# A change to a kernel

A Trainium2 kernel in raw Bass for eight cores. Each change is traced through the code before it is run; then its result is given, and at the end why.

## The inputs

From the reference program:

~~~python
kernel_name = 'mk_flamingo_gated_d1_seqx_r4_6cda47'
~~~

The reference program's inputs, by name, type and shape, before any split over the cores:

~~~text
x: float32 [16, 256, 512]
ctx_2048: float32 [16, 256, 512]
g_xattn: float32 [1]
g_ffn: float32 [1]
L0_xattn_time_decay: float32 [512]
L0_xattn_time_first: float32 [512]
L0_ffn_gate_w: float32 [8, 512]
L0_ffn_wd: float32 [8, 128, 512]
L0_ffn_bd: float32 [8, 128]
L0_ffn_wu: float32 [8, 512, 128]
L0_ffn_bu: float32 [8, 512]
L0_ffn_ws_d: float32 [128, 512]
L0_ffn_bs_d: float32 [128]
L0_ffn_ws_u: float32 [512, 128]
L0_ffn_bs_u: float32 [512]
~~~

## The kernel

This version passes the check below. Parts that the changes do not touch are left out, as marked.

~~~python
import numpy as np
import concourse.bass as bass
from concourse import mybir
from contextlib import ExitStack
B, T, C = 16, 256, 512
NE, BOT = 8, 128
P = 128
CORES = 8
ROWS = B * T // CORES
NT = ROWS // P
TILES_PER_SEQ = T // P
NC = C // P
NH = NE + 1
NG, PER_G = 3, 3
GROUP_H = PER_G * BOT
GROUP = [NE + GROUP_H, GROUP_H, GROUP_H]
GROUP_AT = [0, NC * GROUP[0], NC * (GROUP[0] + GROUP[1])]
WD_COLS = NC * sum(GROUP)
SLOT = P + 1
KB = 64
SPLIT_UP = 3
EPS = 1e-5
O_ID = 0
O_TD = O_ID + P
O_TF = O_TD + NC
O_GX = O_TF + NC
O_IOTA = O_GX + 2
N_SMALL = 160
AT_X = [0] + [C + N_SMALL + C + 2 * C * (t - 1) for t in range(1, NT)]
AT_SMALL = C
AT_CTX = [C + N_SMALL] + [AT_X[t] + C for t in range(1, NT)]
ROW = C + N_SMALL + C + 2 * C * (NT - 1)
def build(nc, rows, bias_up, bias_down, w_down, w_up, out):
    F32, F32R, U32 = mybir.dt.float32, mybir.dt.float32r, mybir.dt.uint32
    ACT = mybir.ActivationFunctionType
    ALU = mybir.AluOpType
    LN_EXP, GELU_TANH = "natural_log_exp_and_others", "gelu_and_others"
    out_d = out.rearrange("(t p) c -> t p c", p=P)
    stack = ExitStack()
    with stack:
        def sb(name, shape, dt=F32):
            return stack.enter_context(nc.sbuf_tensor(name, shape, dt))
        def ps(name, shape):
            return stack.enter_context(nc.psum_tensor(name, shape, F32))
        def sem(name):
            return stack.enter_context(nc.semaphore(name))
        wd_raw = sb("wd_raw", [P, WD_COLS])
        wu_raw = sb("wu_raw", [P, NH, C])
        wd_hi = sb("wd_hi", [P, WD_COLS], F32R)
        wd_lo = sb("wd_lo", [P, WD_COLS], F32R)
        wu_hi = sb("wu_hi", [P, NH, C], F32R)
        wu_lo = sb("wu_lo", [P, NH, C], F32R)
        bu_raw = sb("bu_raw", [KB, C])
        bu = sb("bu", [P, C], F32R)
        bd_raw = sb("bd_raw", [NH, BOT])
        bd_hi, bd_lo = sb("bd_hi", [NH, BOT], F32R), sb("bd_lo", [NH, BOT], F32R)
        bd = sb("bd", [P, sum(GROUP)], F32R)
        pm = sb("pm", [P, P], F32R)
        row = sb("row", [P, ROW])
        pk = sb("pk", [P, NT, C])
        identg = sb("identg", [P, P])
        nd = sb("nd", [P, 2, NC, 2, SLOT])
        decay_row = sb("decay_row", [P, NC, 2, SLOT])
        recip = sb("recip", [P, 2, NC, P])
        normed = sb("normed", [P, C])
        n_hi = sb("n_hi", [P, NC, P], F32R)
        n_lo = sb("n_lo", [P, NC, P], F32R)
        act_h = sb("act_h", [P, NG, PER_G, BOT])
        h_all = sb("h_all", [P, NH, P])
        h_hi = sb("h_hi", [P, NH, P], F32R)
        h_lo = sb("h_lo", [P, NH, P], F32R)
        combT = sb("combT", [P, P], F32R)
        rate, decay = sb("rate", [P, NC]), sb("decay", [P, NC])
        s_old, s_new = sb("s_old", [P, NC]), sb("s_new", [P, NC])
        e2g, tg = sb("e2g", [P, 2]), sb("tg", [P, 2])
        mhalf, minus1 = sb("mhalf", [P, 1]), sb("minus1", [P, 2])
        bn1, mv1 = sb("bn1", [P, NT, 6]), sb("mv1", [P, NT, 2])
        ve1, rs1, nm1 = sb("ve1", [P, NT]), sb("rs1", [P, NT]), sb("nm1", [P, NT])
        bn2, mv2 = sb("bn2", [P, NT + 1, 6]), sb("mv2", [P, NT, 2])
        ve2, rs2 = sb("ve2", [P, NT]), sb("rs2", [P, NT])
        lg, top = sb("lg", [P, NT, NE]), sb("top", [P, NT, 8])
        topi = sb("topi", [P, NT, 8], U32)
        gap, th = sb("gap", [P, NT]), sb("th", [P, NT])
        first, both = sb("first", [P, NT, NE]), sb("both", [P, NT, 2, NE])
        share = sb("share", [P, NT, NH])
        parts = sb("parts", [P, NT, 2, KB // 2], F32R)
        front_ps = ps("front_ps", [P, NC, 2, P])
        down_ps = ps("down_ps", [P, NG, C])
        hT_ps = ps("hT_ps", [P, 2, C])
        up_ps = ps("up_ps", [P, C])
# ... lines 91 to 93 left out
        def xs(t, a=0, b=C):
            return row[:, AT_X[t] + a:AT_X[t] + b]
        def cv(t, a=0, b=C):
            return row[:, AT_CTX[t] + a:AT_CTX[t] + b]
        def x1_half(h):
            return hT_ps[:, h, 0:C // 2]
        def normT_half(h):
            return down_ps[:, NG - 1 - h, 0:C // 2]
        def wd_at(w, g, c):
            at = GROUP_AT[g] + c * GROUP[g]
            return w[:, at:at + GROUP[g]]
        def wd_pair(w, g, half):
            at, n = GROUP_AT[g] + 2 * half * GROUP[g], 2 * GROUP[g]
            return w[:, at:at + n]
        def group_bias(g):
            at = sum(GROUP[:g])
            return bd[:, at:at + GROUP[g]]
        HALVES, WHOLE = [(0, 2), (2, NC)], [(0, NC)]
        PARTS = [HALVES] + [WHOLE] * (NT - 1)
        CUTS = [HALVES] * NT
        ENDS = [WHOLE] * (NT - 1) + [HALVES]
        def count_to(of, t, part=-1):
            before = sum(len(q) for q in of[:t])
            return before + (len(of[t]) if part < 0 else part + 1)
        def parts_to(t, part=-1):
            return count_to(PARTS, t, part)
        def cuts_to(t, part=-1):
            return count_to(CUTS, t, part)
        def ends_to(t, part=-1):
            return count_to(ENDS, t, part)
        ON_ACT = [1, 2, 2, None]
        def scaled_to(t, g):
            return sum(ON_ACT[u] != h for u in range(t + 1) for h in range(NG if u < t else g + 1))
        def low_to(t, g):
            return NG * (t - SPLIT_UP) + g + 1
        x0_in, small_in, bu_in, bd_in = sem("x0_in"), sem("small_in"), sem("bu_in"), sem("bd_in")
        rows_in = [sem(f"rows_in{t}") for t in range(1, NT)]
        wd_in = [sem(f"wd_in{g}") for g in range(NG)]
        wu_in = [sem(f"wu_in{g}") for g in range(NG)]
        out_done = [sem(f"out_done{t}") for t in range(NT)]
        wd_hi_done, wd_lo_done = [sem(f"wd_hi_done{g}") for g in range(NG)], sem("wd_lo_done")
        wd_lo_pool_done, wd_neg_done, wd_sum_done = sem("wd_lo_pool_done"), sem("wd_neg_done"), sem("wd_sum_done")
        wu_hi_done, wu_lo_done = sem("wu_hi_done"), sem("wu_lo_done")
        bu_zero, bu_hi_done, bu_done = sem("bu_zero"), sem("bu_hi_done"), sem("bu_done")
        bd_zero, bd_hi_done, bd_lo_done, bd_done = sem("bd_zero"), sem("bd_hi_done"), sem("bd_lo_done"), sem("bd_done")
        pm_done, comb_zero, parts_zero = sem("pm_done"), sem("comb_zero"), sem("parts_zero")
        u_split, e2g_done, tg_step, identg_done = sem("u_split"), sem("e2g_done"), sem("tg_step"), sem("identg_done")
        decay_step, scales_done = sem("decay_step"), sem("scales_done")
        decay_row_done = [sem(f"decay_row_done{half}") for half in range(2)]
        row_zero = sem("row_zero")
        mhalf_done, minus1_done, share0_done = sem("mhalf_done"), sem("minus1_done"), sem("share0_done")
        bn1_done, mv1_done, ve1_done = sem("bn1_done"), sem("mv1_done"), sem("ve1_done")
        rs1_done, nm1_done = sem("rs1_done"), sem("nm1_done")
        nm_step, nm1_pool_done = sem("nm_step"), sem("nm1_pool_done")
        p_done, pT_half = sem("p_done"), sem("pT_half")
        pv_done, pv_pool_done, pT_done = sem("pv_done"), sem("pv_pool_done"), sem("pT_done")
        sc_done, carry_done, scan_done, nd_done = sem("sc_done"), sem("carry_done"), sem("scan_done"), sem("nd_done")
        ln_done, r0_done, dr_done, r1_done = sem("ln_done"), sem("r0_done"), sem("dr_done"), sem("r1_done")
        y_done, yT_done, x1_done, x1_act_done = sem("y_done"), sem("yT_done"), sem("x1_done"), sem("x1_act_done")
        bn2_done, mv2_done, ve2_done = sem("bn2_done"), sem("mv2_done"), sem("ve2_done")
        rs2_done = sem("rs2_done")
        norm_done, normT_done = sem("norm_done"), sem("normT_done")
        n_hi_done, n_lo_done = sem("n_hi_done"), sem("n_lo_done")
        down_done, gate_step, th_done = sem("down_done"), sem("gate_step"), sem("th_done")
        parts_step, combT_sb = sem("parts_step"), sem("combT_sb")
        gelu_done, hT_done = sem("gelu_done"), sem("hT_done")
        scale_done, scale_act_done = sem("scale_done"), sem("scale_act_done")
        h_out_done, h_lo_done = sem("h_out_done"), sem("h_lo_done")
        up_done, fin_done = sem("up_done"), sem("fin_done")
        GS = 8
        block = stack.enter_context(nc.Block())
        @block.sync
        def _(sp):
            def load_rows(t):
                at = slice(AT_X[t], AT_X[t] + 2 * C)
                sp.dma_start(row[:, at], rows[:, at]).then_inc(rows_in[t - 1], 16)
            def load_down(g):
                at = slice(GROUP_AT[g], GROUP_AT[g] + NC * GROUP[g])
                sp.dma_start(wd_raw[:, at], w_down[:, at]).then_inc(wd_in[g], 16)
            def load_up(g):
                at = slice(PER_G * g, PER_G * (g + 1))
                sp.dma_start(wu_raw[:, at, :].rearrange("p n c -> p (n c)"),
                             w_up[:, PER_G * g * C:PER_G * (g + 1) * C]).then_inc(wu_in[g], 16)
            sp.dma_start(xs(0), rows[:, 0:C]).then_inc(x0_in, 16)
            at = slice(AT_SMALL, AT_CTX[0] + C)
            sp.dma_start(row[:, at], rows[:, at]).then_inc(small_in, 16)
            load_rows(1)
# ... lines 181 to 191 left out
            for t in range(NT):
                for part, (a, b) in enumerate(ENDS[t]):
                    at = slice(a * P, b * P)
                    sp.wait_ge(fin_done, ends_to(t, part))
                    sp.dma_start(out_d[t][:, at], xs(t, a * P, b * P)).then_inc(out_done[t], 16)
            for t in range(NT):
                sp.wait_ge(out_done[t], 16 * len(ENDS[t]))
        @block.tensor
        def _(pe):
            def keep_warm(n, w=ident):
                for _ in range(n):
                    nc.tensor.matmul(up_ps[:, 0:P], w, w, start=True, stop=True)
            def front_part(t, half, k):
                for c in (2 * half, 2 * half + 1):
                    src = pk[:, t, c * P:(c + 1) * P] if k == 1 else cv(t, c * P, (c + 1) * P)
                    last = nc.tensor.transpose(front_ps[:, c, k, :], src, ident)
                return last
            def transpose_first():
                for half in range(2):
                    pe.wait_ge(p_done, half + 1)
                    front_part(0, half, 1)
                    pe.wait_ge(pv_done, half + 1)
                    front_part(0, half, 0).then_inc(pT_done, 1)
            def transpose_front(t):
                if t == 1:
                    pe.wait_ge(pv_pool_done, 1)
                else:
                    pe.wait_ge(pv_done, t + 1)
                for half in range(2):
                    pe.wait_ge(nd_done, NC * (t - 1) + 2 * half + 2)
                    front_part(t, half, 1)
                    front_part(t, half, 0).then_inc(pT_done, 1)
            def place_x0():
                pe.wait_ge(x0_in, 16)
                for h in range(2):
                    nc.tensor.matmul(x1_half(h), ident, xs(0, h * C // 2, (h + 1) * C // 2), start=True, stop=False)
            def add_y0(h):
                pe.wait_ge(identg_done, 1)
                pe.wait_ge(y_done, h + 1)
                for i in range(2):
                    last = nc.tensor.matmul(hT_ps[:, h, i * P:(i + 1) * P], nd[:, 0, 2 * h + i, 0, 0:P], identg[:, :],
                                            start=False, stop=(i == 1))
                last.then_inc(yT_done, 1)
            def transpose_y(t):
                pe.wait_ge(gelu_done, NG * (t - 1) + 2)
                for part, (a, b) in enumerate(CUTS[t]):
                    pe.wait_ge(y_done, cuts_to(t, part))
                    for c in range(a, b):
                        last = nc.tensor.transpose(down_ps[:, 1, c * P:(c + 1) * P], nd[:, t % 2, c, 0, 0:P], ident)
                last.then_inc(yT_done, 1)
            def transpose_normed0(h):
                pe.wait_ge(norm_done, h + 1)
                for i in range(2):
                    c = 2 * h + i
                    last = nc.tensor.transpose(down_ps[:, NG - 1 - h, i * P:(i + 1) * P], normed[:, c * P:(c + 1) * P],
                                               ident)
                last.then_inc(normT_done, 1)
            def transpose_normed(t):
                pe.wait_ge(norm_done, parts_to(t))
                pe.wait_ge(gelu_done, NG * (t - 1) + 3)
                for c in range(NC):
                    last = nc.tensor.transpose(down_ps[:, 2, c * P:(c + 1) * P], normed[:, c * P:(c + 1) * P], ident)
                last.then_inc(normT_done, 1)
            def add_bias(g):
                nc.tensor.matmul(down_ps[:, g, 0:GROUP[g]], pm[:, :], group_bias(g), start=False, stop=True) \
                    .then_inc(down_done, 1)
            def down_high(t, g):
                acc = down_ps[:, g, 0:GROUP[g]]
                if t >= 1:
                    pe.wait_ge(gelu_done, NG * (t - 1) + g + 1)
                if g == 0 and t >= 1:
                    pe.wait_ge(gate_step, GS * (t - 1) + 1)
                if g == 1 and t >= 1:
                    pe.wait_ge(x1_done, t)
                if g == 2 or (g == 1 and t == 0):
                    pe.wait_ge(n_lo_done, parts_to(t))
                if t == 0:
                    pe.wait_ge(wd_hi_done[g], 2)
                for c in range(NC):
                    pe.wait_ge(n_hi_done, parts_to(t, c // 2 if len(PARTS[t]) > 1 else 0))
                    nc.tensor.matmul(acc, n_hi[:, c, :], wd_at(wd_hi, g, c), start=(c == 0), stop=False)
            def down_rest(t, g):
                acc = down_ps[:, g, 0:GROUP[g]]
                pe.wait_ge(n_lo_done, parts_to(t))
                for c in range(NC):
                    nc.tensor.matmul(acc, n_lo[:, c, :], wd_at(wd_hi, g, c), start=False, stop=False)
            def down_low(t, g):
                acc = down_ps[:, g, 0:GROUP[g]]
                for c in range(NC):
                    if g == NG - 1 and c == NC // 2:
                        transpose_h(t, 0)
                    if t == 0 and g == 0 and c == 0:
                        pe.wait_ge(wd_lo_pool_done, 1)
                    elif t == 0 and g < NG - 1:
                        pe.wait_ge(wd_lo_done, NC * g + c)
                    elif t == 0 and c == 0:
                        pe.wait_ge(wd_sum_done, 16)
                    nc.tensor.matmul(acc, n_hi[:, c, :], wd_at(wd_lo, g, c), start=False, stop=False)
                if t == 0 and g == 0:
                    pe.wait_ge(bd_done, 32)
                    pe.wait_ge(pm_done, 2)
                add_bias(g)
            def transpose_h(t, g):
                j = NG * t + g
                if ON_ACT[t] == g:
                    pe.wait_ge(scale_act_done, t + 1)
                else:
                    pe.wait_ge(scale_done, scaled_to(t, g))
                if j < 2:
                    pe.wait_ge(x1_act_done, j + 1)
                else:
                    pe.wait_ge(h_out_done, j - 1)
                    if (j - 2) // NG >= SPLIT_UP:
                        pe.wait_ge(h_lo_done, low_to((j - 2) // NG, (j - 2) % NG))
                for i in range(PER_G):
                    last = nc.tensor.transpose(hT_ps[:, j % 2, i * P:(i + 1) * P], act_h[:, g, i, :], ident)
                last.then_inc(hT_done, 1)
            def transpose_shares(t):
                pe.wait_ge(parts_step, 2 * t + 2)
                pe.wait_ge(h_out_done, NG * t + 1)
                if t >= SPLIT_UP:
                    pe.wait_ge(h_lo_done, low_to(t, 0))
                nc.tensor.transpose(hT_ps[0:KB, t % 2, GROUP_H:GROUP_H + P],
                                    parts[:, t, :, :].rearrange("p k e -> p (k e)").bitcast(F32),
                                    ident)
            def add_shares(t):
                pe.wait_ge(combT_sb, t + 1)
                if t == 0:
                    pe.wait_ge(bu_done, 1)
                nc.tensor.matmul(up_ps[:, :], combT[:, :], bu[:, :], start=False, stop=False)
            def up_plain(t, i):
                g = i // PER_G
                pe.wait_ge(h_out_done, NG * t + g + 1)
                if i == 0 and t >= 1:
                    pe.wait_ge(fin_done, t)
                if t == 0:
                    pe.wait_ge(wu_in[g], 16)
                if i == NH - 1:
                    add_shares(t)
                mm = nc.tensor.matmul(up_ps[:, :], h_all[:, i, :], wu_raw[:, i, :], start=(i == 0), stop=(i == NH - 1))
                if i % PER_G == PER_G - 1:
                    mm.then_inc(up_done, 1)
            def up(t, g):
# ... lines 335 to 341 left out
                for i in at:
                    nc.tensor.matmul(up_ps[:, :], h_hi[:, i, :], wu_hi[:, i, :], start=(i == 0), stop=False)
                pe.wait_ge(h_lo_done, low_to(t, g))
                for i in at:
                    nc.tensor.matmul(up_ps[:, :], h_lo[:, i, :], wu_hi[:, i, :], start=False, stop=False)
                if g == NG - 1:
                    add_shares(t)
                if t == SPLIT_UP:
                    pe.wait_ge(wu_lo_done, PER_G * (g + 1))
                for i in at:
                    last = nc.tensor.matmul(up_ps[:, :], h_hi[:, i, :], wu_lo[:, i, :], start=False,
                                            stop=(i == NH - 1))
                last.then_inc(up_done, 1)
            pe.wait_ge(parts_zero, 1)
            keep_warm(12, parts[:, 0:2, :, :].rearrange("p t k e -> p (t k e)").bitcast(F32))
            pe.wait_ge(small_in, 16)
            transpose_first()
            place_x0()
            keep_warm(20)
            transpose_front(1)
            add_y0(0)
            add_y0(1)
            keep_warm(7)
            transpose_normed0(0)
            transpose_normed0(1)
            down_high(0, 0)
            down_rest(0, 0)
            down_high(0, 1)
            down_low(0, 0)
            down_rest(0, 1)
            down_low(0, 1)
            down_high(0, 2)
            down_rest(0, 2)
            down_low(0, 2)
            transpose_h(0, 1)
            for t in range(NT):
                if t >= 1:
                    for g in range(NG):
                        down_high(t, g)
                        down_rest(t, g)
                        down_low(t, g)
                    transpose_h(t, 1)
                if t == 0:
                    for i in range(PER_G):
                        up_plain(t, i)
                    transpose_shares(t)
                    transpose_h(t, 2)
                    up_plain(t, 3)
                    up_plain(t, 4)
                    transpose_y(t + 1)
                    up_plain(t, 5)
# ... lines 393 to 396 left out
                    up_plain(t, 8)
                elif t < SPLIT_UP:
                    for i in range(PER_G + 1):
                        up_plain(t, i)
# ... lines 401 to 421 left out
        def _(act):
            def exp_k(t):
                if t == 0:
                    act.wait_ge(nm1_done, 1)
                else:
                    act.wait_ge(nm1_pool_done, t)
                for a, b in PARTS[t]:
                    nc.scalar.activation(pk[:, t, a * P:b * P], xs(t, a * P, b * P), ACT.Exp,
                                         bias=nm1[:, t:t + 1], scale=rs1[:, t:t + 1]).then_inc(p_done, 1)
            def decay_rows(half):
                at = slice(2 * half, 2 * half + 2)
                nc.scalar.activation(decay_row[:, at, :, 1:SLOT],
                                     decay[:, at].unsqueeze(2).unsqueeze(3).to_broadcast([P, 2, 2, P]),
                                     ACT.Copy).then_inc(decay_row_done[half], 1)
            def scan_copy(t, half):
                if t >= 2:
                    act.wait_ge(y_done, cuts_to(t - 2))
                    act.wait_ge(carry_done, t)
                act.wait_ge(pT_done, 2 * t + half + 1)
                for c in (2 * half, 2 * half + 1):
                    nc.scalar.activation(nd[:, t % 2, c, :, 1:SLOT], front_ps[:, c, :, :],
                                         ACT.Copy, scale=s_old[:, c:c + 1]).then_inc(sc_done, 1)
            def reciprocals(t, part):
                a, b = CUTS[t][part]
                act.wait_ge(nd_done, NC * t + b)
                if t >= 2:
                    act.wait_ge(y_done, cuts_to(t - 2))
                nc.scalar.activation(recip[:, t % 2, a:b, :], nd[:, t % 2, a:b, 1, 0:P], ACT.Ln).then_inc(ln_done, 1)
                act.wait_ge(ln_done, cuts_to(t, part))
                nc.scalar.activation(recip[:, t % 2, a:b, :], recip[:, t % 2, a:b, :], ACT.Exp,
                                     scale=-1.0).then_inc(r0_done, 1)
            def norm_hi(t):
                if t >= 1:
                    act.wait_ge(down_done, NG * t)
                for part, (a, b) in enumerate(PARTS[t]):
                    act.wait_ge(normT_done, parts_to(t, part))
                    src = normT_half(part) if t == 0 else down_ps[:, 2, :]
                    nc.scalar.activation(n_hi[:, a:b, :].rearrange("p c n -> p (c n)"), src,
                                         ACT.Copy).then_inc(n_hi_done, 1)
            def keep_x1():
                act.wait_ge(yT_done, 2)
                for h in range(2):
                    nc.scalar.activation(xs(0, h * C // 2, (h + 1) * C // 2), x1_half(h),
                                         ACT.Copy).then_inc(x1_act_done, 1)
            def gelu(t, g):
                j = NG * t + g
                act.wait_ge(down_done, j + 1)
                if t >= 1:
                    act.wait_ge(hT_done, j - NG + 1)
                if g == 0:
                    act.wait_ge(gate_step, GS * t + 1)
                at = GROUP[g] - GROUP_H
                nc.scalar.activation(act_h[:, g, :, :].rearrange("p i b -> p (i b)"), down_ps[:, g, at:at + GROUP_H],
                                     ACT.Gelu).then_inc(gelu_done, 1)
            def gate_tanh(t):
                act.wait_ge(gate_step, GS * t + 3)
                nc.scalar.activation(th[:, t:t + 1], gap[:, t:t + 1], ACT.Tanh, scale=-0.5).then_inc(th_done, 1)
            def h_out(t, g):
                j = NG * t + g
                act.wait_ge(hT_done, j + 1)
                to = h_all if t < SPLIT_UP else h_hi
                if t not in (0, SPLIT_UP):
                    act.wait_ge(up_done, j - NG + 1)
                nc.scalar.activation(to[:, PER_G * g:PER_G * (g + 1), :].rearrange("p i n -> p (i n)"),
                                     hT_ps[:, j % 2, 0:GROUP_H], ACT.Copy).then_inc(h_out_done, 1)
            def shares_copy(t):
                act.wait_ge(hT_done, NG * t + NG)
                if t >= 1:
                    act.wait_ge(up_done, NG * t)
                else:
                    act.wait_ge(comb_zero, 1)
                nc.scalar.activation(combT[0:KB, :], hT_ps[0:KB, t % 2, GROUP_H:GROUP_H + P],
                                     ACT.Copy).then_inc(combT_sb, 1)
            def down_high(g, half):
                act.wait_ge(wd_in[g], 16)
                nc.scalar.activation(wd_pair(wd_hi, g, half), wd_pair(wd_raw, g, half),
                                     ACT.Copy).then_inc(wd_hi_done[g], 1)
            def down_negate(g, half):
                act.wait_ge(wd_in[g], 16)
                nc.scalar.activation(wd_pair(wd_lo, g, half), wd_pair(wd_raw, g, half),
                                     ACT.Copy, scale=-1.0).then_inc(wd_neg_done, 1)
            def scale_h(t, g):
                j = NG * t + g
                act.wait_ge(gelu_done, j + 1)
                act.wait_ge(gate_step, GS * t + GS)
                for i in range(PER_G):
                    e = PER_G * g + i
                    last = nc.scalar.activation(act_h[:, g, i, :], act_h[:, g, i, :], ACT.Copy,
                                                scale=share[:, t, e:e + 1])
                last.then_inc(scale_act_done, 1)
            def up_high(i):
                act.wait_ge(wu_in[i // PER_G], 16)
                nc.scalar.activation(wu_hi[:, i, :], wu_raw[:, i, :], ACT.Copy).then_inc(wu_hi_done, 1)
            nc.scalar.preload_act_table_set(LN_EXP)
            act.wait_ge(small_in, 16)
# ... lines 517 to 520 left out
            exp_k(0)
            act.wait_ge(u_split, 2)
            nc.scalar.activation(s_old[:, :], s_old[:, :], ACT.Exp, scale=-1.0).then_inc(scales_done, 1)
            act.wait_ge(scales_done, 1)
            scan_copy(0, 0)
            nc.scalar.activation(s_new[:, :], s_new[:, :], ACT.Exp).then_inc(scales_done, 1)
            scan_copy(0, 1)
            decay_rows(1)
            exp_k(1)
            down_high(0, 0)
            reciprocals(0, 0)
            act.wait_ge(tg_step, 4)
            nc.scalar.activation(identg[:, :], ident, ACT.Copy, scale=tg[:, 0:1]).then_inc(identg_done, 1)
            act.wait_ge(bd_in, 16)
            nc.scalar.activation(bd_hi[:, :], bd_raw[:, :], ACT.Copy).then_inc(bd_hi_done, 1)
            reciprocals(0, 1)
            down_negate(2, 0)
            down_negate(2, 1)
            down_high(0, 1)
            down_high(2, 0)
            down_high(1, 0)
            norm_hi(0)
            down_high(1, 1)
            down_high(2, 1)
            keep_x1()
            nc.scalar.preload_act_table_set(GELU_TANH)
            scan_copy(1, 0)
            scan_copy(1, 1)
            gelu(0, 0)
            gate_tanh(0)
            act.wait_ge(bu_in, 16)
            act.wait_ge(bu_zero, 1)
            nc.scalar.activation(bu[0:KB, :], bu_raw[:, :], ACT.Copy).then_inc(bu_hi_done, 1)
            gelu(0, 1)
            scale_h(0, 1)
            h_out(0, 0)
            gelu(0, 2)
            nc.scalar.preload_act_table_set(LN_EXP)
            reciprocals(1, 0)
            h_out(0, 1)
            reciprocals(1, 1)
            exp_k(2)
            nc.scalar.preload_act_table_set(GELU_TANH)
            shares_copy(0)
            h_out(0, 2)
            scan_copy(2, 0)
            scan_copy(2, 1)
            norm_hi(1)
            up_high(0)
            up_high(1)
            gelu(1, 0)
            gate_tanh(1)
            up_high(2)
            gelu(1, 1)
            nc.scalar.preload_act_table_set(LN_EXP)
            h_out(1, 0)
            reciprocals(2, 0)
            reciprocals(2, 1)
            h_out(1, 1)
            exp_k(3)
            nc.scalar.preload_act_table_set(GELU_TANH)
            gelu(1, 2)
            scale_h(1, 2)
            shares_copy(1)
            h_out(1, 2)
            scan_copy(3, 0)
# ... lines 587 to 617 left out
        def _(dve):
            V = nc.vector
            def measure1(t):
                dve.wait_ge(x0_in if t == 0 else rows_in[t - 1], 16)
                V.bn_stats(bn1[:, t, :], xs(t)).then_inc(bn1_done, 1)
            def merge1(t):
                dve.wait_ge(bn1_done, t + 1)
                V.bn_aggr(mv1[:, t, :], bn1[:, t, :]).then_inc(mv1_done, 1)
                dve.wait_ge(mv1_done, t + 1)
                V.tensor_scalar(ve1[:, t:t + 1], mv1[:, t, 1:2], EPS, None, ALU.add).then_inc(ve1_done, 1)
            def shift1(t):
                dve.wait_ge(rs1_done, t + 1)
                V.scalar_tensor_tensor(nm1[:, t:t + 1], mv1[:, t, 0:1], -1.0, rs1[:, t:t + 1], ALU.mult,
                                       ALU.mult).then_inc(nm1_done, 1)
            def weigh_ctx(t):
                dve.wait_ge(small_in if t == 0 else rows_in[t - 1], 16)
                for part, (a, b) in enumerate(PARTS[t]):
                    dve.wait_ge(p_done, parts_to(t, part))
                    V.tensor_tensor(cv(t, a * P, b * P), cv(t, a * P, b * P), pk[:, t, a * P:b * P],
                                    ALU.mult).then_inc(pv_done, 1)
            def decay_rows(half):
                at = slice(2 * half, 2 * half + 2)
                dve.wait_ge(decay_step, 2)
                V.tensor_copy(decay_row[:, at, :, 1:SLOT],
                              decay[:, at].unsqueeze(2).unsqueeze(3).to_broadcast([P, 2, 2, P])) \
                    .then_inc(decay_row_done[half], 1)
            def carry(t):
                before = nd[:, t % 2, :, :, 0:1]
                if t >= 2:
                    dve.wait_ge(y_done, cuts_to(t - 2))
                if t % TILES_PER_SEQ == 0:
                    V.memset(before, 0.0).then_inc(carry_done, 1)
                else:
                    dve.wait_ge(scan_done, 2 * t)
                    V.tensor_copy(before, nd[:, (t - 1) % 2, :, :, P:SLOT]).then_inc(carry_done, 1)
            def scan(t, half):
                at = slice(2 * half, 2 * half + 2)
                dve.wait_ge(sc_done, NC * t + 2 * half + 2)
                dve.wait_ge(carry_done, t + 1)
                if t == 0:
                    dve.wait_ge(row_zero, 1)
                    dve.wait_ge(decay_row_done[half], 1)
                row = nd[:, t % 2, at, :, :].rearrange("p c k s -> p (c k s)")
                V.tensor_tensor_scan(row, decay_row[:, at, :, :].rearrange("p c k s -> p (c k s)"), row, 0.0,
                                     ALU.mult, ALU.add).then_inc(scan_done, 1)
            def present(t, half):
                dve.wait_ge(scan_done, 2 * t + half + 1)
                if t == 0:
                    dve.wait_ge(scales_done, 2)
                for c in (2 * half, 2 * half + 1):
                    V.scalar_tensor_tensor(nd[:, t % 2, c, :, 0:P], front_ps[:, c, :, :],
                                           s_new[:, c:c + 1], nd[:, t % 2, c, :, 0:P], ALU.mult,
                                           ALU.add).then_inc(nd_done, 1)
            def quotient(t, part):
                a, b = CUTS[t][part]
                r = recip[:, t % 2, a:b, :]
                num, den = nd[:, t % 2, a:b, 0, 0:P], nd[:, t % 2, a:b, 1, 0:P]
                dve.wait_ge(r0_done, cuts_to(t, part))
                V.tensor_tensor(den, den, r, ALU.mult).then_inc(dr_done, 1)
                dve.wait_ge(dr_done, cuts_to(t, part))
                V.scalar_tensor_tensor(r, den, 2.0, r, ALU.subtract, ALU.mult).then_inc(r1_done, 1)
                dve.wait_ge(r1_done, cuts_to(t, part))
                V.tensor_tensor(num, num, r, ALU.mult).then_inc(y_done, 1)
            def residual(t):
                dve.wait_ge(yT_done, parts_to(t))
                V.scalar_tensor_tensor(xs(t), down_ps[:, 1, :], tg[:, 0:1], xs(t), ALU.mult,
                                       ALU.add).then_inc(x1_done, 1)
            def stats2(t):
                if t == 0:
# ... lines 687 to 696 left out
                dve.wait_ge(mv2_done, t + 1)
                V.tensor_scalar(ve2[:, t:t + 1], mv2[:, t, 1:2], EPS, None, ALU.add).then_inc(ve2_done, 1)
            def norm(t):
                dve.wait_ge(rs2_done, t + 1)
                if t >= 1:
                    dve.wait_ge(normT_done, parts_to(t - 1))
                for part, (a, b) in enumerate(PARTS[t]):
                    src = x1_half(part) if t == 0 else xs(t)
                    V.tensor_scalar(normed[:, a * P:b * P], src, mv2[:, t, 0:1], rs2[:, t:t + 1], ALU.subtract,
                                    ALU.mult).then_inc(norm_done, 1)
            def norm_lo(t):
                if t >= 1:
                    dve.wait_ge(down_done, NG * t)
                for part, (a, b) in enumerate(PARTS[t]):
                    dve.wait_ge(n_hi_done, parts_to(t, part))
                    src = normT_half(part) if t == 0 else down_ps[:, 2, :]
                    V.tensor_tensor(n_lo[:, a:b, :].rearrange("p c n -> p (c n)"), src,
                                    n_hi[:, a:b, :].rearrange("p c n -> p (c n)").bitcast(F32),
                                    ALU.subtract).then_inc(n_lo_done, 1)
            def routing(t):
                base = GS * t
                dve.wait_ge(down_done, NG * t + 1)
                V.tensor_copy(lg[:, t, :], down_ps[:, 0, 0:NE]).then_inc(gate_step, 1)
                dve.wait_ge(gate_step, base + 1)
                V.max(top[:, t, :], lg[:, t, :]).then_inc(gate_step, 1)
                dve.wait_ge(gate_step, base + 2)
                V.tensor_tensor(gap[:, t:t + 1], top[:, t, 0:1], top[:, t, 1:2], ALU.subtract).then_inc(gate_step, 1)
                V.max_index(topi[:, t, :], top[:, t, :], lg[:, t, :]).then_inc(gate_step, 1)
                dve.wait_ge(gate_step, base + 4)
                V.tensor_scalar(first[:, t, :], iota, topi[:, t, 0:1], None, ALU.is_equal).then_inc(gate_step, 1)
                dve.wait_ge(gate_step, base + 5)
                V.scalar_tensor_tensor(both[:, t, 0, :], iota, topi[:, t, 1:2], first[:, t, :], ALU.is_equal,
                                       ALU.add).then_inc(gate_step, 1)
                V.scalar_tensor_tensor(both[:, t, 1, :], iota, topi[:, t, 1:2], first[:, t, :], ALU.is_equal,
                                       ALU.subtract).then_inc(gate_step, 1)
            def shares(t):
                dve.wait_ge(th_done, t + 1)
                dve.wait_ge(gate_step, GS * t + 7)
                V.scalar_tensor_tensor(share[:, t, 1:NH], both[:, t, 1, :], th[:, t:t + 1], both[:, t, 0, :], ALU.mult,
                                       ALU.add).then_inc(gate_step, 1)
            def down_low(g, c):
                dve.wait_ge(wd_hi_done[g], c // 2 + 1)
                V.tensor_tensor(wd_at(wd_lo, g, c), wd_at(wd_raw, g, c), wd_at(wd_hi, g, c).bitcast(F32),
                                ALU.subtract).then_inc(wd_lo_done, 1)
            def up_low(i):
                dve.wait_ge(wu_hi_done, i + 1)
                V.tensor_tensor(wu_lo[:, i, :], wu_raw[:, i, :], wu_hi[:, i, :].bitcast(F32),
                                ALU.subtract).then_inc(wu_lo_done, 1)
            def scale(t, g):
                j = NG * t + g
                dve.wait_ge(gelu_done, j + 1)
                if g == 0:
                    dve.wait_ge(gate_step, GS * t + GS)
                    if t == 0:
                        dve.wait_ge(share0_done, 1)
                V.tensor_tensor(act_h[:, g, :, :], act_h[:, g, :, :],
                                share[:, t, PER_G * g:PER_G * (g + 1)].unsqueeze(2).to_broadcast([P, PER_G, BOT]),
                                ALU.mult).then_inc(scale_done, 1)
            def h_low(t, g):
                j = NG * t + g
                at = slice(PER_G * g, PER_G * (g + 1))
                dve.wait_ge(h_out_done, j + 1)
                V.tensor_tensor(h_lo[:, at, :].rearrange("p i n -> p (i n)"), hT_ps[:, j % 2, 0:GROUP_H],
                                h_hi[:, at, :].rearrange("p i n -> p (i n)").bitcast(F32),
                                ALU.subtract).then_inc(h_lo_done, 1)
            def finish(t):
                dve.wait_ge(up_done, NG * t + NG)
                if t == 0:
                    dve.wait_ge(tg_step, 4)
                    dve.wait_ge(x1_act_done, 2)
                for a, b in ENDS[t]:
                    V.scalar_tensor_tensor(xs(t, a * P, b * P), up_ps[:, a * P:b * P], tg[:, 1:2],
                                           xs(t, a * P, b * P), ALU.mult, ALU.add).then_inc(fin_done, 1)
            V.memset(bd[:, :].bitcast(F32), 0.0).then_inc(bd_zero, 1)
            V.memset(combT[:, :].bitcast(F32), 0.0).then_inc(comb_zero, 1)
# ... lines 772 to 775 left out
            dve.wait_ge(small_in, 16)
            V.tensor_scalar(s_old[:, :], sm[:, O_TF:O_TF + NC], 0.0, None, ALU.max).then_inc(u_split, 1)
            V.tensor_scalar(s_new[:, :], sm[:, O_TF:O_TF + NC], 0.0, None, ALU.min).then_inc(u_split, 1)
            shift1(0)
            decay_rows(0)
            weigh_ctx(0)
            measure1(1)
            merge1(1)
            scan(0, 0)
            present(0, 0)
            scan(0, 1)
            present(0, 1)
            quotient(0, 0)
            quotient(0, 1)
            stats2(0)
            down_low(0, 1)
            norm(0)
            down_low(0, 2)
            norm_lo(0)
            down_low(0, 3)
            for c in range(NC):
                down_low(1, c)
            routing(0)
            shares(0)
            scale(0, 0)
            carry(1)
            scan(1, 0)
            measure1(2)
            merge1(2)
            present(1, 0)
            scan(1, 1)
            present(1, 1)
            scale(0, 2)
            quotient(1, 0)
            quotient(1, 1)
            weigh_ctx(2)
            residual(1)
            stats2(1)
            norm(1)
            carry(2)
            scan(2, 0)
            norm_lo(1)
# ... lines 818 to 868 left out
        def _(pool):
            Q = nc.gpsimd
            def rstd1(t):
                pool.wait_ge(ve1_done, t + 1)
                Q.tensor_tensor(rs1[:, t:t + 1], ve1[:, t:t + 1], mhalf[:, :], ALU.pow).then_inc(rs1_done, 1)
            def shift1(t):
                pool.wait_ge(rs1_done, t + 1)
                Q.tensor_tensor(nm1[:, t:t + 1], mv1[:, t, 0:1], rs1[:, t:t + 1], ALU.mult).then_inc(nm_step, 1)
                pool.wait_ge(nm_step, t)
                Q.tensor_tensor(nm1[:, t:t + 1], nm1[:, t:t + 1], minus1[:, 0:1], ALU.mult).then_inc(nm1_pool_done, 1)
            def gates():
                pool.wait_ge(e2g_done, 1)
                Q.tensor_tensor(tg[:, :], e2g[:, :], minus1[:, :], ALU.subtract).then_inc(tg_step, 1)
                pool.wait_ge(tg_step, 1)
                Q.tensor_tensor(tg[:, :], tg[:, :], minus1[:, :], ALU.pow).then_inc(tg_step, 1)
                pool.wait_ge(tg_step, 2)
                Q.tensor_scalar(tg[:, 0:1], tg[:, 0:1], 2.0, -1.0, ALU.mult, ALU.add).then_inc(tg_step, 1)
                Q.tensor_scalar(tg[:, 1:2], tg[:, 1:2], -1.0, 0.5, ALU.mult, ALU.add).then_inc(tg_step, 1)
            def rstd2(t):
                pool.wait_ge(ve2_done, t + 1)
                Q.tensor_tensor(rs2[:, t:t + 1], ve2[:, t:t + 1], mhalf[:, :], ALU.pow).then_inc(rs2_done, 1)
            def place_bias(k, half, ready):
                pool.wait_ge(ready, 1)
                Q.dma_start(bd[k:k + 1, NE:].rearrange("o (n b) -> o n b", b=BOT).bitcast(F32),
                            half[:, :].bitcast(F32)).then_inc(bd_done, 16)
            def share_parts(t):
                pool.wait_ge(gate_step, GS * t + GS)
                high = parts[:, t, :, 0:NH]
                Q.tensor_copy(high, share[:, t, :].unsqueeze(1).to_broadcast([P, 2, NH])).then_inc(parts_step, 1)
                pool.wait_ge(parts_step, 2 * t + 1)
                Q.tensor_tensor(parts[:, t, 0, NH:2 * NH], share[:, t, :], parts[:, t, 0, 0:NH].bitcast(F32),
                                ALU.subtract).then_inc(parts_step, 1)
            Q.memset(parts[:, :, :, :].bitcast(F32), 0.0).then_inc(parts_zero, 1)
            Q.memset(mhalf[:, :], -0.5).then_inc(mhalf_done, 1)
            Q.memset(decay_row[:, :, :, 0:1], 0.0).then_inc(row_zero, 1)
            Q.memset(pm[:, :].bitcast(F32), 0.0).then_inc(pm_done, 1)
            Q.memset(share[:, :, 0], 2.0).then_inc(share0_done, 1)
            pool.wait_ge(pm_done, 1)
            Q.memset(pm[0:2, :].bitcast(F32), 1.0).then_inc(pm_done, 1)
            Q.memset(minus1[:, :], -1.0).then_inc(minus1_done, 1)
            pool.wait_ge(mhalf_done, 1)
            pool.wait_ge(minus1_done, 1)
            rstd1(0)
            gates()
            rstd1(1)
            shift1(1)
            pool.wait_ge(bd_hi_done, 1)
            Q.tensor_tensor(bd_lo[:, :], bd_raw[:, :], bd_hi[:, :].bitcast(F32), ALU.subtract).then_inc(bd_lo_done, 1)
            pool.wait_ge(scan_done, 2)
            pool.wait_ge(rows_in[0], 16)
            pool.wait_ge(p_done, parts_to(1))
            pool.wait_ge(bd_lo_done, 1)
            Q.tensor_tensor(cv(1), cv(1), pk[:, 1, :], ALU.mult).then_inc(pv_pool_done, 1)
            pool.wait_ge(bd_zero, 1)
            place_bias(0, bd_hi, bd_hi_done)
            place_bias(1, bd_lo, bd_lo_done)
            pool.wait_ge(wd_neg_done, 2)
            at = slice(GROUP_AT[NG - 1], GROUP_AT[NG - 1] + NC * GROUP[NG - 1])
            Q.dma_start(wd_lo[:, at], wd_raw[:, at], accum_op=ALU.add).then_inc(wd_sum_done, 16)
            rstd2(0)
            pool.wait_ge(wd_hi_done[0], 1)
            pool.wait_ge(pv_pool_done, 1)
            Q.tensor_tensor(wd_at(wd_lo, 0, 0), wd_at(wd_raw, 0, 0), wd_at(wd_hi, 0, 0).bitcast(F32),
                            ALU.subtract).then_inc(wd_lo_pool_done, 1)
            pool.wait_ge(parts_zero, 1)
            pool.wait_ge(share0_done, 1)
            share_parts(0)
            rstd1(2)
            shift1(2)
            pool.wait_ge(wd_lo_pool_done, 1)
            pool.wait_ge(bu_hi_done, 1)
            pool.wait_ge(parts_step, 2)
            pool.wait_ge(pv_done, 3)
            Q.tensor_tensor(bu[KB // 2:KB, :], bu_raw[KB // 2:KB, :], bu[KB // 2:KB, :].bitcast(F32),
                            ALU.subtract).then_inc(bu_done, 1)
            pool.wait_ge(bu_done, 1)
            rstd2(1)
            rstd1(3)
            shift1(3)
            share_parts(1)
            rstd2(2)
            share_parts(2)
            rstd2(3)
            share_parts(3)
def kernel(x, ctx_2048, g_xattn, g_ffn, L0_xattn_time_decay, L0_xattn_time_first, L0_ffn_gate_w, L0_ffn_wd,
# ... lines 954 to 956 left out
    def a(v):
        return np.asarray(v)
    rows = np.concatenate([a(L0_ffn_gate_w), a(L0_ffn_ws_d), a(L0_ffn_wd).reshape(NE * BOT, C)])
    cols = rows.reshape(-1, NC, P).transpose(2, 1, 0)
    at = np.cumsum([0] + GROUP)
    w_down = np.concatenate([cols[:, :, at[g]:at[g + 1]].reshape(P, -1) for g in range(NG)], axis=1)
    wu_all = np.concatenate([a(L0_ffn_ws_u)[None], a(L0_ffn_wu)])
# ... lines 964 to 975 left out
    def rows_of(k):
        x_k, ctx_k = (a(v).reshape(CORES, NT, P, C)[k] for v in (x, ctx_2048))
        pieces = [x_k[0], smalls, ctx_k[0]]
        for t in range(1, NT):
            pieces += [x_k[t], ctx_k[t]]
        return np.ascontiguousarray(np.concatenate(pieces, axis=1))
    nc = bacc.Bacc("TRN2", target_bir_lowering=False, num_devices=CORES)
    shared = {"bias_up": bias_up, "bias_down": bias_down, "w_down": w_down, "w_up": w_up}
    per_core = [{"rows": rows_of(k), **shared} for k in range(CORES)]
    aps = [nc.dram_tensor(name, v.shape, mybir.dt.from_np(v.dtype), kind="ExternalInput").ap()
           for name, v in per_core[0].items()]
    out = nc.dram_tensor("out", (ROWS, C), mybir.dt.float32, kind="ExternalOutput").ap()
# ... lines 988 to 991 left out
~~~

## The check

Each version is built for the chip and then run in the instruction-level simulator with its race detector on. The run must end, and the outputs must be finite and agree with the reference within bounds. A version can fail by a data race, a semaphore race, a deadlock, NaN or inf, wrong values, a read of memory that it has not written, or a refusal by the build. The simulator fills memory that was never written with NaN and refuses most reads of bytes that still belong to an earlier tile.

## Change 1, to the kernel above

~~~diff
--- before.py
+++ after.py
@@ -63,6 +63,7 @@
         decay_row = sb("decay_row", [P, NC, 2, SLOT])
         recip = sb("recip", [P, 2, NC, P])
         normed = sb("normed", [P, C])
+        n_raw = sb("n_raw", [P, NC, P])
         n_hi = sb("n_hi", [P, NC, P], F32R)
         n_lo = sb("n_lo", [P, NC, P], F32R)
         act_h = sb("act_h", [P, NG, PER_G, BOT])
@@ -132,7 +133,8 @@
         wu_in = [sem(f"wu_in{g}") for g in range(NG)]
         out_done = [sem(f"out_done{t}") for t in range(NT)]
         wd_hi_done, wd_lo_done = [sem(f"wd_hi_done{g}") for g in range(NG)], sem("wd_lo_done")
-        wd_lo_pool_done, wd_neg_done, wd_sum_done = sem("wd_lo_pool_done"), sem("wd_neg_done"), sem("wd_sum_done")
+        wd_lo_pool_done, wd_neg_done = sem("wd_lo_pool_done"), sem("wd_neg_done")
+        wd_sum_done = [sem(f"wd_sum_done{g}") for g in range(NG)]
         wu_hi_done, wu_lo_done = sem("wu_hi_done"), sem("wu_lo_done")
         bu_zero, bu_hi_done, bu_done = sem("bu_zero"), sem("bu_hi_done"), sem("bu_done")
         bd_zero, bd_hi_done, bd_lo_done, bd_done = sem("bd_zero"), sem("bd_hi_done"), sem("bd_lo_done"), sem("bd_done")
@@ -153,7 +155,7 @@
         bn2_done, mv2_done, ve2_done = sem("bn2_done"), sem("mv2_done"), sem("ve2_done")
         rs2_done = sem("rs2_done")
         norm_done, normT_done = sem("norm_done"), sem("normT_done")
-        n_hi_done, n_lo_done = sem("n_hi_done"), sem("n_lo_done")
+        n_hi_done, n_lo_done, n_raw_done = sem("n_hi_done"), sem("n_lo_done"), sem("n_raw_done")
         down_done, gate_step, th_done = sem("down_done"), sem("gate_step"), sem("th_done")
         parts_step, combT_sb = sem("parts_step"), sem("combT_sb")
         gelu_done, hT_done = sem("gelu_done"), sem("hT_done")
@@ -265,7 +267,7 @@
                     pe.wait_ge(x1_done, t)
                 if g == 2 or (g == 1 and t == 0):
                     pe.wait_ge(n_lo_done, parts_to(t))
-                if t == 0:
+                if (t, g) in ((0, 0), (0, 2), (1, 1)):
                     pe.wait_ge(wd_hi_done[g], 2)
                 for c in range(NC):
                     pe.wait_ge(n_hi_done, parts_to(t, c // 2 if len(PARTS[t]) > 1 else 0))
@@ -282,14 +284,22 @@
                         transpose_h(t, 0)
                     if t == 0 and g == 0 and c == 0:
                         pe.wait_ge(wd_lo_pool_done, 1)
-                    elif t == 0 and g < NG - 1:
-                        pe.wait_ge(wd_lo_done, NC * g + c)
-                    elif t == 0 and c == 0:
-                        pe.wait_ge(wd_sum_done, 16)
+                    elif t == 0 and g == 0:
+                        pe.wait_ge(wd_lo_done, c)
+                    elif (t, g) in ((0, 2), (1, 1)) and c == 0:
+                        pe.wait_ge(wd_sum_done[g], 16)
                     nc.tensor.matmul(acc, n_hi[:, c, :], wd_at(wd_lo, g, c), start=False, stop=False)
                 if t == 0 and g == 0:
                     pe.wait_ge(bd_done, 32)
                     pe.wait_ge(pm_done, 2)
+                add_bias(g)
+            def down_plain(g):
+                acc = down_ps[:, g, 0:GROUP[g]]
+                pe.wait_ge(wd_in[g], 16)
+                pe.wait_ge(n_lo_done, 2)
+                pe.wait_ge(n_raw_done, 2)
+                for c in range(NC):
+                    nc.tensor.matmul(acc, n_raw[:, c, :], wd_at(wd_raw, g, c), start=(c == 0), stop=False)
                 add_bias(g)
             def transpose_h(t, g):
                 j = NG * t + g
@@ -366,10 +376,8 @@
             transpose_normed0(1)
             down_high(0, 0)
             down_rest(0, 0)
-            down_high(0, 1)
             down_low(0, 0)
-            down_rest(0, 1)
-            down_low(0, 1)
+            down_plain(1)
             down_high(0, 2)
             down_rest(0, 2)
             down_low(0, 2)
@@ -458,6 +466,10 @@
                     src = normT_half(part) if t == 0 else down_ps[:, 2, :]
                     nc.scalar.activation(n_hi[:, a:b, :].rearrange("p c n -> p (c n)"), src,
                                          ACT.Copy).then_inc(n_hi_done, 1)
+            def keep_n():
+                for h in range(2):
+                    nc.scalar.activation(n_raw[:, 2 * h:2 * h + 2, :].rearrange("p c n -> p (c n)"), normT_half(h),
+                                         ACT.Copy).then_inc(n_raw_done, 1)
             def keep_x1():
                 act.wait_ge(yT_done, 2)
                 for h in range(2):
@@ -538,11 +550,12 @@
             down_negate(2, 1)
             down_high(0, 1)
             down_high(2, 0)
-            down_high(1, 0)
+            down_negate(1, 0)
             norm_hi(0)
-            down_high(1, 1)
+            keep_n()
             down_high(2, 1)
             keep_x1()
+            down_negate(1, 1)
             nc.scalar.preload_act_table_set(GELU_TANH)
             scan_copy(1, 0)
             scan_copy(1, 1)
@@ -563,6 +576,8 @@
             nc.scalar.preload_act_table_set(GELU_TANH)
             shares_copy(0)
             h_out(0, 2)
+            down_high(1, 0)
+            down_high(1, 1)
             scan_copy(2, 0)
             scan_copy(2, 1)
             norm_hi(1)
@@ -793,8 +808,6 @@
             down_low(0, 2)
             norm_lo(0)
             down_low(0, 3)
-            for c in range(NC):
-                down_low(1, c)
             routing(0)
             shares(0)
             scale(0, 0)
@@ -891,6 +904,10 @@
                 pool.wait_ge(ready, 1)
                 Q.dma_start(bd[k:k + 1, NE:].rearrange("o (n b) -> o n b", b=BOT).bitcast(F32),
                             half[:, :].bitcast(F32)).then_inc(bd_done, 16)
+            def add_raw(g, negated):
+                pool.wait_ge(wd_neg_done, negated)
+                at = slice(GROUP_AT[g], GROUP_AT[g] + NC * GROUP[g])
+                Q.dma_start(wd_lo[:, at], wd_raw[:, at], accum_op=ALU.add).then_inc(wd_sum_done[g], 16)
             def share_parts(t):
                 pool.wait_ge(gate_step, GS * t + GS)
                 high = parts[:, t, :, 0:NH]
@@ -922,14 +939,13 @@
             pool.wait_ge(bd_zero, 1)
             place_bias(0, bd_hi, bd_hi_done)
             place_bias(1, bd_lo, bd_lo_done)
-            pool.wait_ge(wd_neg_done, 2)
-            at = slice(GROUP_AT[NG - 1], GROUP_AT[NG - 1] + NC * GROUP[NG - 1])
-            Q.dma_start(wd_lo[:, at], wd_raw[:, at], accum_op=ALU.add).then_inc(wd_sum_done, 16)
+            add_raw(2, 2)
             rstd2(0)
             pool.wait_ge(wd_hi_done[0], 1)
             pool.wait_ge(pv_pool_done, 1)
             Q.tensor_tensor(wd_at(wd_lo, 0, 0), wd_at(wd_raw, 0, 0), wd_at(wd_hi, 0, 0).bitcast(F32),
                             ALU.subtract).then_inc(wd_lo_pool_done, 1)
+            add_raw(1, 4)
             pool.wait_ge(parts_zero, 1)
             pool.wait_ge(share0_done, 1)
             share_parts(0)
~~~

### Trace

1. Hunks in order.
 - New `n_raw`, [P, 4, 128] fp32, 2048 B per partition.
 - `wd_sum_done` becomes a list of three semaphores; new `n_raw_done`.
 - PE `down_high` waits on `wd_hi_done[g]` only at (0,0), (0,2), (1,1).
 - PE `down_low` waits change; new `down_plain(g)` reads `n_raw` and `wd_raw` and writes a `down_ps` bank.
 - PE order at t=0: group 1 goes through `down_plain(1)` only.
 - ACT: new `keep_n` reads `normT_half` and writes `n_raw`; `down_negate(1, *)` takes two places; `down_high(1, *)` moves after `h_out(0, 2)`.
 - DVE: four `down_low(1, c)` are removed.
 - Pool: `add_raw(g, negated)`, called as (2,2) and (1,4).

2. Space and operands. The large tensors include three `wd_*` of 18560 B, three `wu_*` of 18432 B, `row` 17024 B, and three `h_*` of 4608 B; with the rest they come to about 190 KB against roughly 208 KiB usable, so 2 KiB more fits. `down_plain` multiplies fp32 by fp32 into 384 columns, 1536 B, inside one bank. Its group then ends with `add_bias`, whose operands are F32R. `up_plain` already puts fp32 matmuls and the F32R `add_shares` into one group, and fp32 accumulates in PSUM either way.

3. Who writes wd_hi group 1 before its first read? `down_high(1, 0)` and `down_high(1, 1)` on ACT raise `wd_hi_done[1]` to 2. The first reader is now PE `down_high(1, 1)` with t=1, g=1, and `(1, 1)` is in the tuple, so it waits for 2. `down_rest(1, 1)` and t=2, 3 follow on the PE queue. At t=0 no call reads wd_hi group 1.

4. Who writes wd_lo group 1? `down_negate(1, 0)` and `(1, 1)` put the negated rounded values there and raise `wd_neg_done` to 3 and 4, after group 2's 1 and 2; all four come from ACT in order. Pool's `add_raw(2, 2)` waits for 2, `add_raw(1, 4)` for 4, so each DMA accumulate starts after its own halves. It adds 16 to `wd_sum_done[1]`, its own semaphore with one increment. PE `down_low(1, 1)` waits for `wd_sum_done[1]` at 16 at c=0. Nobody else writes those bytes now that the DVE calls are gone. `(0, 2)` waits likewise on `wd_sum_done[2]`.

5. `wd_lo_done` counts. With group 1 gone from DVE, the increments are `down_low(0, 1..3)`, giving 3. PE waits at c=1, 2, 3 for 1, 2, 3. No printed wait asks for more; DVE and ACT tails are left out.

6. Can Pool's wait for 4 close a cycle? ACT reaches `down_negate(1, 1)` after `norm_hi(0)`, `keep_n`, `down_high(2, 1)` and `keep_x1`. `norm_hi(0)` needs `normT_done`, hence `norm_done`, hence `rs2_done` from Pool's `rstd2(0)`, which stands before `add_raw(1, 4)`. `keep_x1` needs `yT_done` 2, which PE raised before the transposes of normed. So ACT arrives without anything behind Pool's wait. `share_parts(0)` comes after it, needed by `transpose_shares(0)`, which is later in PE than `down_plain(1)`. `down_high(1, 0)` on ACT follows `h_out(0, 2)`, which needs PE's `transpose_h(0, 2)`; that comes before t=1 needs group 1. No cycle appears in the printed lines.

7. `down_plain(1)` against earlier readers of its bank. It writes `down_ps[:, 1, 0:384]`. Bank 1 held `normT_half(1)`, read by `norm_hi`, `norm_lo` and `keep_n`. The waits `n_lo_done` 2 and `n_raw_done` 2 cover the last two, and `norm_lo` waited on `n_hi_done`. Bank 2 is written next by `down_high(0, 2)`, on the same PE queue after those waits. `down_done` still reaches 1, 2, 3 in group order, and `bd_done` and `pm_done` were waited on in `down_low(0, 0)`. The values also fit: `n_raw` times `wd_raw` is the full fp32 product that the three split products approximated.

8. `keep_n` itself. Is its data ready? It has no wait, but ACT's strict FIFO puts it behind `norm_hi(0)`, whose waits for `normT_done` 1 and 2 cover both halves. PE does not overwrite either bank before `n_raw_done` 2. So the values are sound.

9. Are the banks free of the other engine while `keep_n` reads? `normT_half(0)` is `down_ps[:, 2, 0:256]`, bank 2; `normT_half(1)` is bank 1. DVE reads both in `norm_lo(0)`:
 - part 0: `dve.wait_ge(n_hi_done, 1)`, reads bank 2, all partitions;
 - part 1: waits for 2, reads bank 1.
 ACT issues `norm_hi` part 0 (bank 2, `n_hi_done` 1), part 1 (bank 1, `n_hi_done` 2), `keep_n` h=0 (bank 2), `keep_n` h=1 (bank 1). No line of `keep_n` waits for `n_lo_done`, and no line of `norm_lo` waits for `n_raw_done`.

10. Does another chain order them? Between `norm_hi(0)` and `keep_n` nothing stands on ACT. DVE has `norm(0)`, `down_low(0, 2)`, then `norm_lo(0)`, none of which depends on `keep_n`. The common successor is `down_plain`, after both. So the pair is unordered in either direction. On the clock, `norm_lo` part 0 may start at `n_hi_done` 1, while ACT spends one 256-column copy on bank 1 and then returns to bank 2; a DVE read of 256 columns from PSUM lasts about as long, so overlap is near at hand. Part 1 against `keep_n` h=1 has the same form.

11. Is read against read a fault? The Trainium skill's PSUM page says any two engines on one bank and quadrant collide, ScalarE read with VectorE read included, with an error and wrong data for the readers. The kernel's own lines respect this: `gelu` for g == 0 waits `act.wait_ge(gate_step, GS * t + 1)`, though it needs nothing from `lg`; that wait only keeps its read of bank 0 apart from DVE's `tensor_copy`. `keep_x1` shares its banks with DVE's `norm(0)`, but it lies behind `normT_done`, hence behind `norm_done`. `present` waits through the scan for `sc_done` of its bank. `keep_n` is the one printed place where two engines read a bank unordered.

12. Weighing. Weights, counts, values and progress close in steps 3 to 8. What is left is the unordered ACT and DVE access to banks 2 and 1 of `down_ps`, present on every run since no semaphore separates them. The doubt is whether the race detector counts two reads as a bank conflict; the chip does, and the `gelu` wait suggests that the kernel had to satisfy it. The forecast is a data race between `keep_n` and `norm_lo(0)` on a PSUM bank.

Verdict before the run: it fails with a data race (chance of passing: 30 in 100).

### Result

The version failed with a data race.

~~~text
PsumBankConflict: PSUM bank conflict (core 0): Activation READ(down_ps) and the earlier DVE READ(down_ps) both use PSUM bank 4, partitions 0-31, and nothing orders them: the earlier instruction is DVE instruction #37 and engine Activation is only synchronized with DVE instructions through #35.
Prior Instruction I-986 : DVE TensorTensor wait:S[n_hi_done]>=1 out=[dt.float32r@n_lo_set:[[512, 128], [1, 256]]] in=[dt.float32@down_ps_set+1024:[[1536, 128], [1, 256]], dt.float32@n_hi_set:[[512, 128], [1, 256]]] op=AluOpType.subtract  update:S[n_lo_done]++1
Current Instruction I-700 : ACT Activation out=[dt.float32@n_raw_set:[[512, 128], [1, 256]]] in=[dt.float32@down_ps_set+1024:[[1536, 128], [1, 256]], 0, 1, 0] func=ActivationFunctionType.Copy  update:S[n_raw_done]++1
~~~

## Trying a fix

Steps 9 to 11 found it: I-700 is `keep_n` at h=0 and I-986 is `norm_lo(0)` part 0; offset 1024 is `down_ps[:, 2]`, PSUM bank 4. `keep_n` must follow each `norm_lo` half, so h=1 needs its wait too.

~~~diff
--- before.py
+++ after.py
@@ -469,4 +469,5 @@
             def keep_n():
                 for h in range(2):
+                    act.wait_ge(n_lo_done, h + 1)
                     nc.scalar.activation(n_raw[:, 2 * h:2 * h + 2, :].rearrange("p c n -> p (c n)"), normT_half(h),
                                          ACT.Copy).then_inc(n_raw_done, 1)
~~~

`n_lo_done` reaches 1 after DVE's bank 4 read and 2 after its bank 3 read, so each copy follows the DVE read of its bank. `norm_lo(0)` needs only `n_hi_done` and earlier ACT work such as `down_high(0, 1)`, so the new waits close no cycle. No count or space changes. The remaining risk is a second fault in the moved group 1 weights or in left-out lines, which the first report hid. Chance of passing: 87 in 100.

The patched version passed the check.

The pass confirms that the two waits remove the reported conflict and hide no second fault in the simulator; no chip ran the patched version. It cures the fault: each copy in `keep_n` now follows the `norm_lo(0)` read of its own bank. The order added is no more than needed, and `keep_n` at h=0 may still overlap `norm_lo` part 1. Overlap on one bank is given up; change 1 stays whole.

## Why change 1 failed

The Trainium skill's PSUM page decides the case: two different engines must not use one bank and quadrant at the same time, reads against reads included. Before the change, `norm_hi` was ACT's only printed reader of the `normT_half` data (`gelu` reads these banks later, after the products), and `n_hi_done` put `norm_lo` behind it.

A chip could be harmed: the same page reports ScalarE read with VectorE read raising `PSUM_COLLISION`, with mostly wrong data for the readers, when they overlap. No chip run of this kernel is shown.

The trace in hindsight. Steps 9 and 10 decided it, and both hold. The recounts hold too: 18560, 18432, 17024 and 4608 B, `wd_lo_done` at 3, `wd_neg_done` at 4.

The result settles the doubt in step 12, whether two reads count as a bank conflict: they do. The patched version's pass supports the value, count and progress checks of steps 3 to 8 in the simulator. The conflict that step 10 adds for h=1 was not reported by name; the wait for 2 orders it. Step 5 and the "one printed place" of step 11 leave the omitted ACT and DVE lines open.

To carry over. When a change adds an access to a PSUM bank, look for a chain of waits that orders it against every access by another engine to the same bank and quadrant, reads against reads included. Waits for the producer, and a consumer that waits for both, do not order the readers.
